# A change to a kernel

A Trainium2 kernel in raw Bass for eight cores. Each change is traced through the code before it is run; then its result is given, and at the end why.

## The inputs

The reference program's inputs, by name, type and shape, before any split over the cores:

~~~text
L0_attn_x: float32 [8, 256, 128]
L0_attn_Wq: float32 [16, 64, 128]
L0_attn_Wk: float32 [16, 64, 128]
L0_attn_Wv: float32 [16, 64, 128]
L0_attn_Wo: float32 [128, 1024]
L0_attn_bo: float32 [128]
L0_ffn_Wqkv: float32 [6, 128, 3072]
L0_ffn_q_scale: float32 [6, 64]
L0_ffn_k_scale: float32 [6, 64]
L0_ffn_Wo: float32 [6, 1024, 128]
L0_ffn_ln_g: float32 [6, 128]
L0_ffn_ln_b: float32 [6, 128]
L0_ffn_W1: float32 [6, 128, 682]
L0_ffn_b1: float32 [6, 682]
L0_ffn_W2: float32 [6, 341, 128]
L0_ffn_b2: float32 [6, 128]
L0_c: float32 [8, 128]
L0_wmod: float32 [128, 768]
L1_attn_Wq: float32 [128, 1024]
L1_attn_Wk: float32 [128, 1024]
L1_attn_Wv: float32 [128, 1024]
L1_attn_Wo: float32 [1024, 128]
L1_ffn_w_gate: float32 [352, 128]
L1_ffn_w_up: float32 [352, 128]
L1_ffn_w_down: float32 [128, 352]
L1_c: float32 [8, 128]
L1_wmod: float32 [128, 768]
~~~

## The kernel

This version passes the check below. Parts that the changes do not touch are left out, as marked.

~~~python
from contextlib import ExitStack
import numpy as np
import concourse.bass as bass
from concourse import mybir
ALU = mybir.AluOpType
ACT = mybir.ActivationFunctionType
AX = mybir.AxisListType
F32 = mybir.dt.float32
BF16 = mybir.dt.bfloat16
P = 128
NCORES = 8
S = 256
DH = 64
PAIRS = 8
INNER = PAIRS * P
DEPTH = 6
WIN = 32
# ... lines 18 to 22 left out
FIRST = 8
# ... lines 24 to 27 left out
MASKED = -1.0e30
# ... lines 29 to 31 left out
QUADS = PAIRS // 2
ITEMS = DEPTH * 2 * QUADS
QUARTER = DH // 4
ROTARY_ORDER = np.concatenate([np.arange(a, a + QUARTER) for a in (0, DH // 2, QUARTER, 3 * QUARTER)])
PARTNERS = [(i + QUARTER) % WIN for i in range(WIN)]
class Chain:
    def __init__(self, e, sem, base):
        self.e, self.sem, self.base, self.n = e, sem, base, 0
# ... lines 40 to 43 left out
def build(nc, xT, cT, wmod, bo, w0, w1, wl, f1, f2, cols, tabs, mask, mats, wgu, wd, out):
    ctx = ExitStack()
    with ctx:
        def sb(name, shape, dt=F32):
            return ctx.enter_context(nc.sbuf_tensor(name, shape, dt))
        def sem(name):
            return ctx.enter_context(nc.semaphore(name))
# ... lines 51 to 62 left out
        MSK = sb("MSK", [P, 2, P])
        MSKB = sb("MSKB", [P, 2, 2 * P], BF16)
        MAT = sb("MAT", [P, 5, P])
        IDB = sb("IDB", [P, P], BF16)
# ... lines 67 to 77 left out
        lpt = sb("lpt", [P, 2, 4 * DH])
        lk = sb("lk", [P, PAIRS, WIN + S])
# ... lines 80 to 88 left out
        qkT = sb("qkT", [P, PAIRS, 2, S])
        vb = sb("vb", [P, PAIRS, 2, P])
# ... lines 91 to 96 left out
        rs = sb("rs", [P, 2, 16])
# ... lines 98 to 107 left out
        pe_ = share(2048, 2, 1024)
        pn = share(4096, 2, 1024)
# ... lines 110 to 127 left out
        s_mat = [sem("s_mat0"), sem("s_mat1")]
# ... lines 129 to 131 left out
        s_co = sem("s_co")
# ... lines 133 to 143 left out
        s_m = sem("s_m")
        s_qk = sem("s_qk")
        s_sq = sem("s_sq")
        s_ssq = sem("s_ssq")
        s_t1 = sem("s_t1")
        s_ln = sem("s_ln")
        s_rn = sem("s_rn")
        s_pz = sem("s_pz")
        s_kn = sem("s_kn")
        s_vev = sem("s_vev")
        s_sc = sem("s_sc")
        s_mx = sem("s_mx")
        s_nb = sem("s_nb")
        s_exp = sem("s_exp")
        s_rs = sem("s_rs")
        s_pn = sem("s_pn")
        s_pt = sem("s_pt")
        s_av = sem("s_av")
        s_oev = sem("s_oev")
        s_wo = sem("s_wo")
        s_wl = [sem("s_wl0"), sem("s_wl1")]
        s_wf = [sem("s_wf0"), sem("s_wf1")]
        s_lt = sem("s_lt")
        s_sh = sem("s_sh")
        s_t2 = sem("s_t2")
        s_add = sem("s_add")
        s_vp = sem("s_vp")
        f_mid = sem("f_mid")
        f_cen = sem("f_cen")
        f_sq = sem("f_sq")
        f_xg = sem("f_xg")
        f_var = sem("f_var")
        f_ln = sem("f_ln")
        f_rs = sem("f_rs")
        f_n = sem("f_n")
        f_h = sem("f_h")
        f_gate = sem("f_gate")
        f_a = sem("f_a")
        f_out = sem("f_out")
        g_qk = sem("g_qk")
        g_vp = sem("g_vp")
        g_qev = sem("g_qev")
        g_vev = sem("g_vev")
        g_sc = sem("g_sc")
        g_d = sem("g_d")
        g_mx = sem("g_mx")
        g_exp = sem("g_exp")
# ... lines 191 to 196 stand in the diff
        g_pta = sem("g_pta")
        g_ptv = sem("g_ptv")
        g_av = sem("g_av")
        g_oev = sem("g_oev")
        g_wo = sem("g_wo")
        g_res = sem("g_res")
        l_res = sem("l_res")
        n_cen = sem("n_cen")
        n_sq = sem("n_sq")
        n_var = sem("n_var")
        n_ln = sem("n_ln")
        n_rs = sem("n_rs")
        n_xn = sem("n_xn")
        n_h = sem("n_h")
        n_diag = sem("n_diag")
        s_idle = sem("s_idle")
        n_row = sem("n_row")
        f_ge = sem("f_ge")
        f_gu = sem("f_gu")
        f_y = sem("f_y")
        q_abs = sem("q_abs")
        q_sgn = sem("q_sgn")
        q_op = [sem("q_op0"), sem("q_op1")]
        q_sc = sem("q_sc")
        q_sp = sem("q_sp")
        q_q = sem("q_q")
        q_t = sem("q_t")
        q_wt = sem("q_wt")
        q_gu = sem("q_gu")
        q_silu = sem("q_silu")
        q_mul = sem("q_mul")
        q_ev = sem("q_ev")
        q_y = sem("q_y")
        q_res = sem("q_res")
        COUNTERS = [g_av, g_d, g_exp, g_mx, g_oev, g_pn, g_pta, g_ptv, g_qev, g_qk, g_res, g_sc, g_tp,
                    g_vev, g_vp, g_w, g_wo, g_f]
        MEAN, CENTRE, ONES, IDN, HEADS2 = (MAT[:, i, :] for i in range(5))
        B_LN = 1
        B_EARLY = 0, 4
        HALVES = slice(0, HALF), slice(HALF, S)
        def keep_warm(e, bank, times):
            for _ in range(times):
                e.matmul(PS[:, bank, 0:P], idle[:, :], idle[:, :], start=True, stop=True)
# ... lines 240 to 253 left out
        def ln_apply(e, call, k, scale, offset, c=slice(0, S)):
            g, o = MOD[:, k, scale:scale + 1], MOD[:, k, offset:offset + 1]
            e.wait_ge(n_rs, call + 1)
            e.scalar_tensor_tensor(out=xc[:, c], in0=PS[:, B_LN, c], scalar=g, in1=xq[:, c],
                                   op0=ALU.mult, op1=ALU.mult).then_inc(n_xn, 1)
# ... lines 259 to 261 left out
            else:
                for h in range(2):
                    r = slice(h * DH, (h + 1) * DH)
                    i = e.tensor_scalar(XS[r, 0, h:h + S], xc[r, :], o[r, :], None, ALU.add)
                i.then_inc(n_h, 1)
        def rows_dve(e):
            for i, j in enumerate((4, 3)):
                x = e.tensor_scalar(diag[:, i, :], IDN, MOD[:, 1, j:j + 1], float(P), ALU.mult, ALU.mult)
# ... lines 270 to 292 left out
        def tokens_dve(e):
            e.wait_ge(n_rs, 5)
            for j, c in enumerate(HALVES):
                i = e.scalar_tensor_tensor(out=xc[:, c], in0=PS[:, B_LN, c], scalar=dev[:, j:j + 1], in1=rows[:, 0, :],
                                           op0=ALU.mult, op1=ALU.mult)
# ... lines 298 to 301 left out
        def mod_pe(e, k, columns, bank):
# ... lines 303 to 305 left out
            i.then_inc(s_m, 1)
        def mod_dve(e, chain, k, bank, a, b):
            chain(e.tensor_copy(MOD[:, k, a:b], PS[:, bank, a:b]))
            for j in range(a, b):
                g = MOD[:, k, j:j + 1]
                sg, ab = MT[:, 0:1, j // 3], MT[:, 1:2, j // 3]
                if j % 3 == 1:
                    chain(e.tensor_scalar(g, g, 1.0, None, ALU.add))
                if j % 3 == 2:
                    e.tensor_scalar(sg, g, 0.0, 2.0, ALU.is_ge, ALU.mult)
                    chain(e.scalar_tensor_tensor(out=ab, in0=g, scalar=-1.0, in1=g, op0=ALU.mult, op1=ALU.max))
                    e.tensor_scalar(sg, sg, -1.0, None, ALU.add)
                    chain(e.tensor_scalar(ab, ab, 0.25, None, ALU.max))
                    chain(e.tensor_tensor(g, sg, ab, ALU.mult))
        NS, LAST = PAIRS, 12
        HEADS = [(i // 2, slice(i % 2 * DH, (i % 2 + 1) * DH), slice(i * WIN, (i + 1) * WIN)) for i in range(4)]
        BY_VECTOR = 2
# ... lines 323 to 326 left out
        def steps(e, base, stages, beside=None):
            for s in range(NS + LAST):
                for stage, lag in stages:
                    if 0 <= s - lag < NS:
# ... lines 331 to 336 left out
        def rounds(order, after=()):
            for r in range(2 * DEPTH + 4):
                for stage, times, offset in order:
# ... lines 340 to 346 left out
        def local_pe(e):
# ... lines 348 to 365 left out
            def project_v(n):
                l, j, g = place(n)
                if g % 2 == 0:
# ... lines 369 to 376 left out
                    for b in range(4):
                        a = j * HALF + b * WIN
                        for i, (c, r, q) in enumerate(HEADS):
                            m = e.matmul(PS[q, B_V, b * P:(b + 1) * P].rearrange("p (a d) -> p a d", a=2),
                                         XS[:, l % 2, a:a + WIN], wv[:, i, :, :], start=True, stop=True)
                    m.then_inc(s_vp, 1)
            def norms(n):
# ... lines 384 to 389 left out
                for u in range(4):
                    for c, r, q in HEADS:
                        a = c * HALF + u * WIN
                        i = e.matmul(PS[q, B_NORM, 2 * HALF + u:2 * HALF + u + 1], sq[:, p, a:a + WIN],
                                     ONES[:, r.start:r.start + 1], start=True, stop=True)
                i.then_inc(s_ssq, 1)
            def scores(n):
# ... lines 397 to 401 left out
                e.matmul(PS[:, B_SCORE, 0:4 * DH], IDB[:, :], MSKB[:, j, :], start=True, stop=False,
                         skip_group_check=True)
                for u in range(4):
                    for c, r, q in HEADS:
                        a = j * HALF + u * WIN
                        i = e.matmul(PS[q, B_SCORE, u * DH:(u + 1) * DH],
                                     qk[r, p, c * HALF + u * WIN:c * HALF + (u + 1) * WIN],
                                     lk[r, 2 * g + c, a:a + 2 * WIN],
                                     start=False, stop=(u == 3), skip_group_check=True)
                i.then_inc(s_sc, 1)
            def values(n):
# ... lines 413 to 420 left out
                blocks_ = [(j, b, b * DH + WIN, DH if b < 3 else WIN, b * WIN) for b in range(4)]
                if j:
                    blocks_.append((0, 3, 0, WIN, 0))
                for s, (k, b, a, w, o) in enumerate(blocks_):
                    d = b * 4 * DH + g * DH
                    for c, r, q in HEADS:
                        i = e.matmul(PS[r, B_VALUES[c], o:o + w], lv_[q, l % 2, k, d:d + DH], lpt[q, p, a:a + w],
# ... lines 428 to 505 left out
        def local_act(e):
# ... lines 507 to 531 left out
            def exps(n, h):
# ... lines 533 to 538 left out
                for u in (2 * h, 2 * h + 1):
                    x = e.activation(pe_[:, p, u * DH:(u + 1) * DH], PS[:, B_SCORE, u * DH:(u + 1) * DH],
# ... lines 541 to 552 left out
                    e.wait_ge(s_wo, n - 1)
                a, b = B_VALUES
                e.activation(ot[:, p, :].rearrange("p (c n) -> p c n", c=2), PS[:, a:b + 1, 0:HALF],
                             ACT.Copy).then_inc(s_oev, 1)
            def spread(f):
                e.wait_ge(f_cen, f + 1)
                e.activation(c2[:, :], PS[:, B_FFN, 0:HALF], ACT.Square).then_inc(f_sq, 1)
            def deviation(f):
                e.wait_ge(f_var, f + 1)
                e.activation(rstd[:, :], PS[:, B_FFN, 0:HALF], ACT.Ln, bias=KC[:, 2:3]).then_inc(f_ln, 1)
                e.wait_ge(f_ln, f + 1)
                e.activation(rstd[:, :], rstd[:, :], ACT.Exp, scale=-0.5).then_inc(f_rs, 1)
            def gate_table(f):
                e.preload_act_table_set("gelu_and_others")
            def gates(f):
                l = f // 2
                e.wait_ge(f_gate, f + 1)
                if f:
                    e.wait_ge(f_gu, 3 * f)
                for i, (o, w) in enumerate(FCH):
                    b = l * NV + C_B1G + i
                    e.activation(ga[0:w, i, :], PS[0:w, B_FFN, i * HALF:(i + 1) * HALF], ACT.Gelu,
                                 bias=CO[0:w, b:b + 1]).then_inc(f_ge, 1)
                e.preload_act_table_set("natural_log_exp_and_others")
            def half_square(n):
                ln_square(e, 2, HALVES[0])
            def half_deviation(n):
                ln_deviation(e, 2, HALVES[0])
            def evac_early(t):
                e.wait_ge(s_early, t + 1)
                e.activation(qkT[:, t, :, 0:HALF],
                             PS[:, B_EARLY[t % 2], 0:2 * HALF].rearrange("p (i n) -> p i n", i=2), ACT.Copy)
                e.activation(vb[:, t, 0, :], PS[:, B_EARLY[t % 2], 2 * HALF:3 * HALF], ACT.Copy).then_inc(s_eev, 1)
            def magnitudes(n):
                e.wait_ge(s_add, ITEMS)
                quant_act(e, 2 + n)
                quant_sign(e, 2 + n)
            rounds([
                (norms, 4, -1), (exps_high, 4, -2), (evac_v, 4, -1), (evac_early, 8, -2), (evac, 4, -3),
                (squares, 4, 0), (magnitudes, 2, 0), (exps_low, 4, -1), (norms, 4, 0), (half_square, 1, 0),
                (exps_high, 4, -1), (evac_early, 8, -1), (evac_v, 4, 0), (half_deviation, 1, 0), (evac, 4, -2),
                (evac_early, 8, 0), (squares, 4, 1), (exps_low, 4, 0), (norms, 4, 1), (exps_high, 4, 0),
                (evac_v, 4, 1), (evac, 4, -1), (evac_early, 8, 1), (magnitudes, 2, 1), (squares, 4, 2),
                (exps_low, 4, 1), (exps_high, 4, 1), (evac_early, 8, 2), (spread, 1, -1), (norms, 4, 2),
# ... lines 597 to 603 stand in the diff
                if n >= 2:
                    e.wait_ge(s_add, n - 1)
                e.stream_shuffle(rt[:, p, :], PS[:, p, :], PARTNERS).then_inc(s_sh, 1)
            def rotary(n):
                l, j, g = place(n)
                p = n % 2
                e.wait_ge(s_sq, n + 1)
                if n % (2 * QUADS) == 0:
                    e.wait_ge(s_lt, 4 * (l + 1))
                table = LT[:, l % 2, 0:2, j * HALF:(j + 1) * HALF].unsqueeze(2).broadcast_to([P, 2, 2, HALF])
                e.tensor_tensor(t1[:, p, :].rearrange("p (i c n) -> p i c n", i=2, c=2),
                                PS[:, p, :].rearrange("p (i c n) -> p i c n", i=2, c=2), table,
                                ALU.mult).then_inc(s_t1, 1)
            def keys(n):
                l, j, g = place(n)
                p = n % 2
                e.wait_ge(s_rn, n + 1)
                if n >= 4:
                    e.wait_ge(s_exp, n - 3)
                e.tensor_scalar(rq[:, n % 4, :], rn[:, p, 2 * HALF:2 * HALF + 4], 1e12, None, ALU.min)
                e.wait_ge(s_add, n + 1)
                e.scalar_tensor_tensor(out=lk[:, 2 * g:2 * g + 2, WIN + j * HALF:WIN + (j + 1) * HALF],
                                       in0=rn[:, p, 0:2 * HALF].rearrange("p (c n) -> p c n", c=2), scalar=1e12,
                                       in1=qk[:, p, 2 * HALF:4 * HALF].rearrange("p (c n) -> p c n", c=2),
                                       op0=ALU.min, op1=ALU.mult).then_inc(s_kn, 1)
            def maxima(n):
                p = n % 2
                e.wait_ge(s_sc, n + 1)
                top = PS[:, B_SCORE, 4 * DH:4 * DH + 4]
                e.tensor_reduce(top, PS[:, B_SCORE, 0:4 * DH].rearrange("p (u k) -> p u k", u=4),
                                AX.X, ALU.max).then_inc(s_mx, 1)
                e.wait_ge(s_mx, n + 1)
                e.scalar_tensor_tensor(out=nb[:, p, :], in0=top, scalar=-1.0, in1=rq[:, n % 4, :],
                                       op0=ALU.mult, op1=ALU.mult).then_inc(s_nb, 1)
            def sums(n):
                p = n % 2
                e.wait_ge(s_exp, n + 1)
                if n >= 2:
                    e.wait_ge(s_pn, n - 1)
                e.reciprocal(rs[:, p, 0:4], sm[:, p, 0:4]).then_inc(s_rs, 1)
            def turn(n):
                p = n % 2
                e.wait_ge(s_pn, n + 1)
                if n >= 2:
                    e.wait_ge(s_av, n - 1)
                e.transpose(lpt[:, p, :], pn[:, p, 0:4 * DH]).then_inc(s_pt, 1)
            def middle(f):
                l, j = divmod(f, 2)
                e.wait_ge(s_wo, (f + 1) * QUADS)
                if f:
                    e.wait_ge(f_cen, f)
                for h in range(2):
                    r, a = slice(h * DH, (h + 1) * DH), j * HALF + h
                    i = e.tensor_tensor(RM[r, a:a + HALF], PS[r, B_WO, 0:HALF], XS[r, l % 2, a:a + HALF], ALU.add)
                i.then_inc(f_mid, 1)
            def gains(f):
                l = f // 2
                e.wait_ge(f_sq, f + 1)
                e.tensor_scalar(xg[:, :], PS[:, B_FFN, 0:HALF], CO[:, l * NV + C_G:l * NV + C_G + 1], None,
                                ALU.mult).then_inc(f_xg, 1)
            def normed(f):
                l = f // 2
                e.wait_ge(f_rs, f + 1)
                e.tensor_tensor(xg[:, :], xg[:, :], rstd[:, :], ALU.mult).then_inc(f_n, 1)
                e.wait_ge(f_n, f + 1)
                e.tensor_scalar(hl[:, :], xg[:, :], CO[:, l * NV + C_B:l * NV + C_B + 1], None,
                                ALU.add).then_inc(f_h, 1)
            def gated(f):
                l = f // 2
                e.wait_ge(f_a, f + 1)
                for i, (o, w) in enumerate(FCH):
                    b = l * NV + C_B1A + i
                    e.wait_ge(f_ge, 3 * f + i + 1)
                    if f:
                        e.wait_ge(f_y, f)
                    e.scalar_tensor_tensor(out=hg[0:w, i, :], in0=PS[0:w, B_V, i * HALF:(i + 1) * HALF],
                                           scalar=CO[0:w, b:b + 1], in1=ga[0:w, i, :],
                                           op0=ALU.add, op1=ALU.mult).then_inc(f_gu, 1)
            def finish(f):
                l, j = divmod(f, 2)
                e.wait_ge(f_y, f + 1)
                for h in range(2):
                    r, a = slice(h * DH, (h + 1) * DH), j * HALF + h
                    out = XS[r, (l + 1) % 2, a:a + HALF] if l + 1 < DEPTH else R[r, j * HALF:(j + 1) * HALF]
                    i = e.scalar_tensor_tensor(out=out, in0=PS[r, B_FFN, 0:HALF],
                                               scalar=CO[r, l * NV + C_B2:l * NV + C_B2 + 1],
                                               in1=RM[r, a:a + HALF], op0=ALU.add, op1=ALU.add)
                i.then_inc(f_out, 1)
            def join(n):
                e.wait_ge(f_out, 2 * DEPTH - 1 + n)
                c = HALVES[n]
                e.scalar_tensor_tensor(out=X[:, c], in0=R[:, c], scalar=MOD[:, 0, 5:6], in1=X[:, c],
# ... lines 696 to 701 stand in the diff
                    e.wait_ge(s_sc, ITEMS)
                for o in range(4 * n, 4 * n + 4):
                    quant(e, 2 + o // OPS, o % OPS)
            rounds([
# ... lines 706 to 712 stand in the diff
                (gated, 1, -1), (turn, 4, 1), (finish, 1, -1), (join, 2, 1), (keys, 4, 3)],
                (quantize, join, half_apply))
        def rotary_table(e, l, i):
            if l >= 2:
                e.wait_ge(s_t1, (l - 1) * 2 * QUADS)
            c = l * NV + (C_QS, C_KS, C_QSR, C_KSR)[i]
            e.tensor_scalar(LT[:, l % 2, i, :], TAB[:, i, :], CO[:, c:c + 1], None, ALU.mult).then_inc(s_lt, 1)
        def local_pool(e):
            def table(n):
                if n >= 4:
                    rotary_table(e, n // 4, n % 4)
            def rotated(n):
                l, j, g = place(n)
                p = n % 2
                if n % (2 * QUADS) == 0:
                    e.wait_ge(s_lt, 4 * (l + 1))
                e.wait_ge(s_sh, n + 1)
                table = LT[:, l % 2, 2:4, j * HALF:(j + 1) * HALF].unsqueeze(2).broadcast_to([P, 2, 2, HALF])
                x = rt[:, p, :].rearrange("p (i c n) -> p i c n", i=2, c=2)
                e.tensor_tensor(x, x, table, ALU.mult).then_inc(s_t2, 1)
            def add(n):
                p = n % 2
                e.wait_ge(s_t1, n + 1)
                e.wait_ge(s_t2, n + 1)
                if n >= 2:
                    e.wait_ge(s_sc, n - 1)
                e.tensor_tensor(qk[:, p, :], t1[:, p, :], rt[:, p, :], ALU.add).then_inc(s_add, 1)
            def divide(n):
                p = n % 2
                e.wait_ge(s_rs, n + 1)
                if n >= 2:
                    e.wait_ge(s_pt, n - 1)
                e.tensor_tensor(pn[:, p, 0:256].rearrange("p (g k) -> p g k", g=4),
                                pe_[:, p, 0:256].rearrange("p (g k) -> p g k", g=4),
                                rs[:, p, 0:4].unsqueeze(2).broadcast_to([P, 4, DH]), ALU.mult).then_inc(s_pn, 1)
            def signs(n):
                quant_pool(e, 2 + n)
            rounds([
                (rotated, 4, 0), (add, 4, 0), (table, 2, 4), (divide, 4, -1), (rotated, 4, 1), (add, 4, 1),
                (table, 2, 5), (signs, 2, 0), (divide, 4, 0), (rotated, 4, 2), (signs, 2, 1), (add, 4, 2),
                (divide, 4, 1), (rotated, 4, 3), (add, 4, 3), (divide, 4, 2)],
                (signs,))
        def score_bank(k, n, j):
# ... lines 756 to 758 left out
        def block_pe(e, k):
            new = slice(k * HALF, S)
            def project(t, n):
                if t == 0:
                    e.wait_ge(n_h, 3 * k + 1)
                    if k:
                        e.wait_ge(s_eev, PAIRS)
# ... lines 766 to 787 left out
            def scores(t, n):
# ... lines 789 to 793 left out
                for j in range(2):
                    for h in range(2):
                        r = slice(h * DH, (h + 1) * DH)
# ... lines 797 to 800 left out
            def turn(t, n):
                p = t % 2
                e.wait_ge(g_pn, FIRST + n + 1)
                e.wait_ge(g_pta, FIRST + n)
                e.wait_ge(g_ptv, FIRST + n)
                for h in range(2):
                    for kt in range(2):
                        for j in range(2):
                            o = kt * S + j * P
                            c = (2 * h + j) * S + kt * P
                            i = e.transpose(PS[:, 4 + h, o:o + P], pn[:, p, c:c + P], IDN)
                i.then_inc(g_tp, 1)
            def values(t, n):
# ... lines 814 to 817 left out
                for h in range(2):
                    for kt in range(2):
                        i = e.matmul(PS[h * DH:(h + 1) * DH, 6, 0:S],
                                     vb[:, t, kt, h * DH:(h + 1) * DH], pt[:, p, h, kt, :],
                                     start=(kt == 0), stop=(kt == 1), skip_group_check=True)
                i.then_inc(g_av, 1)
            def project_out(t, n):
# ... lines 825 to 828 left out
                i = e.matmul(PS[:, 7, 0:S], WB[:, 3 * INNER + t * P:3 * INNER + (t + 1) * P],
                             ot[:, p, :], start=(t == 0), stop=(t == NS - 1))
# ... lines 831 to 834 left out
            order = ([(scores, 1), (project, 0), (project_v, 0), (project_out, 6), (values, 4), (turn, 3)],
                     [(scores, 1), (project_v, 0), (project, 0), (project_out, 7), (values, 5), (turn, 4)])[k]
            steps(e, k * NS, order, fill)
        def block_act(e, k):
            new = slice(k * HALF, S)
            def evac_qk(t, n):
                e.wait_ge(g_qk, FIRST + n + 1)
                if k:
                    e.wait_ge(g_vp, FIRST + n + 1)
                    e.wait_ge(g_sc, FIRST + 2 * (n - PAIRS + 1))
# ... lines 845 to 852 left out
                e.wait_ge(g_exp, FIRST + n - 1)
                e.activation(s1[:, t % 2, 0:2 * S], PS[:, 2, :], ACT.Copy).then_inc(g_cp, 1)
            def evac_v(t, n):
                e.wait_ge(g_vp, FIRST + n + 1)
                e.wait_ge(g_av, FIRST + n - 7)
                if k:
                    e.wait_ge(g_qk, FIRST + n + 1)
                e.activation(vb[:, t, k:, :], new_values(k).rearrange("p (j d) -> p j d", d=P),
                             ACT.Copy).then_inc(g_vev, 1)
            def exps(t, n):
                p = t % 2
                e.wait_ge(g_d if k else g_mx, FIRST + (2 * n + 2 if k else n + 1))
                e.wait_ge(g_pn, FIRST + n - 1)
                e.wait_ge(g_w, FIRST + n - 1)
                if k == 0:
                    for g in range(4):
                        i = e.activation(pe_[:, p, g * S:(g + 1) * S], s1[:, p, g * S:(g + 1) * S],
                                         ACT.Exp, bias=nb[:, p, g:g + 1], scale=-SC0 * FILL,
                                         accum_out=sm[:, p, g:g + 1])
                    i.then_inc(g_exp, 1)
                else:
                    a, d = (v[:, p, :].rearrange("p (g k) -> p g k", k=4)[:, :, 1:4] for v in (al, dl))
                    e.wait_ge(g_dl, n - PAIRS + 1)
                    e.activation(a, d, ACT.Exp, scale=DH ** -0.5)
                    e.activation(pe_[:, p, :], s1[:, p, :], ACT.Exp,
                                 scale=DH ** -0.5).then_inc(g_exp, 1)
            def evac_pt(t, n):
                p = t % 2
                e.wait_ge(g_tp, FIRST + n + 1)
                e.wait_ge(g_av, FIRST + n - 1)
                e.activation(pt[:, p, 0, :, :].rearrange("p a n -> p (a n)"), PS[:, 4, :],
                             ACT.Copy).then_inc(g_pta, 1)
                if k and t < PAIRS - BY_VECTOR:
                    e.activation(pt[:, p, 1, :, :].rearrange("p a n -> p (a n)"), PS[:, 5, :],
                                 ACT.Copy).then_inc(g_ptv, 1)
            def evac_o(t, n):
                p = t % 2
                e.wait_ge(g_av, FIRST + n + 1)
                e.wait_ge(g_wo, FIRST + n - 1)
                e.activation(ot[:, p, :], PS[:, 6, 0:S], ACT.Copy).then_inc(g_oev, 1)
            def magnitudes(s):
                if s in WEIGHTS_ABS:
                    quant_act(e, WEIGHTS_ABS.index(s))
                    quant_sign(e, WEIGHTS_ABS.index(s))
# ... lines 897 to 902 stand in the diff
            def soft(t, n):
                p = t % 2
                chain = Chain(e, s_cs, before * SOFT[0] + (n - before) * SOFT[k])
                e.wait_ge(g_exp, FIRST + n - 1)
                if k == 0:
                    s1v = s1[:, p, :].rearrange("p (j n) -> p j n", j=2)
                    e.wait_ge(g_sc, FIRST + 2 * n + 2)
                    chain(e.tensor_scalar(s1v[:, 1, :], PS[:, 3, :], 0.0, None, ALU.is_equal))
                    e.wait_ge(g_cp, n + 1)
                    e.scalar_tensor_tensor(out=s1v[:, 0, :], in0=PS[:, 2, :], scalar=0.0, in1=s1v[:, 0, :],
                                           op0=ALU.is_equal, op1=ALU.subtract).then_inc(g_d, 1)
                    e.tensor_tensor(s1v[:, 1, :], s1v[:, 1, :], PS[:, 3, :], ALU.subtract).then_inc(g_d, 1)
                    e.wait_ge(g_d, FIRST + 2 * n + 2)
                    chain(e.tensor_reduce(mx[:, p, 0:4], s1[:, p, :].rearrange("p (g q) -> p g q", g=4),
                                          AX.X, ALU.min))
                    e.tensor_scalar(nb[:, p, :], mx[:, p, 0:4], SC0 * FILL, None, ALU.mult).then_inc(g_mx, 1)
                else:
                    for j in range(2):
                        e.wait_ge(g_sc, FIRST + 2 * n + j + 1)
                        i = e.tensor_reduce(bm[:, p, 8 * j:8 * j + 8],
                                            PS[:, score_bank(k, n, j), :].rearrange("p (g q) -> p g q", g=8),
                                            AX.X, ALU.max)
                    chain(i)
                    e.tensor_tensor_scan(mx[:, p, :], LIM[:, :], bm[:, p, :], 0.0, ALU.min, ALU.max).then_inc(g_mx, 1)
                    e.wait_ge(g_mx, FIRST + n + 1)
                    for j in range(2):
                        e.tensor_tensor(
                            s1[:, p, j * 512:(j + 1) * 512].rearrange("p (g q) -> p g q", g=8),
                            PS[:, score_bank(k, n, j), :].rearrange("p (g q) -> p g q", g=8),
                            mx[:, p, 8 * j:8 * j + 8].rearrange("p (g o) -> p g o", o=1)
                            .broadcast_to([P, 8, 64]), ALU.subtract).then_inc(g_d, 1)
                assert chain.n == SOFT[k]
            def weights(t, n):
                p = t % 2
                e.wait_ge(g_exp, FIRST + n + 1)
                e.wait_ge(g_pn, FIRST + n - 1)
                if k == 0:
                    e.reciprocal(rs[:, p, 0:4], sm[:, p, 0:4]).then_inc(g_w, 1)
                    return
                chain = Chain(e, s_cw, (n - before) * WGHT[k])
                chain(e.tensor_reduce(sm[:, p, :], pe_[:, p, :].rearrange("p (g q) -> p g q", g=16),
                                      AX.X, ALU.add))
                chain(e.tensor_tensor_scan(ls[:, p, :], al[:, p, :], sm[:, p, :], 0.0, ALU.mult, ALU.add))
                e.reciprocal(wt[:, p, :], ls[:, p, :]).then_inc(g_w, 1)
                assert chain.n == WGHT[k], chain.n
            def evac_pt(t, n):
                p = t % 2
                if k and t < PAIRS - BY_VECTOR:
                    return
                e.wait_ge(g_tp, FIRST + n + 1)
                e.wait_ge(g_av, FIRST + n - 1)
# ... lines 954 to 960 stand in the diff
                    e.tensor_tensor(pn[:, p, :].rearrange("p (g q) -> p g q", g=16),
                                    pe_[:, p, :].rearrange("p (g q) -> p g q", g=16),
                                    wt[:, p, :].unsqueeze(2).broadcast_to([P, 16, 64]), ALU.mult).then_inc(g_pn, 1)
            def residual(t, n):
                if t == NS - 1:
                    e.wait_ge(g_wo, FIRST + n + 1)
# ... lines 967 to 982 stand in the diff
                    v = [a[:, p, :].rearrange("p (g q) -> p g q", g=4) for a in (pn, pe_)]
                    f = rs[:, p, 0:4].rearrange("p (g o) -> p g o", o=1).broadcast_to([P, 4, S])
                else:
                    chain = Chain(e, s_cp, (n - before) * 3)
                    w, a, u = (v[:, p, :].rearrange("p (g k) -> p g k", k=4) for v in (wt, al, rs))
                    chain(e.tensor_tensor(u[:, :, 0:3], w[:, :, 0:3], a[:, :, 1:4], ALU.mult))
                    for i in (2, 1, 0):
                        j = e.tensor_tensor(w[:, :, i:i + 1], u[:, :, i:i + 1], w[:, :, i + 1:i + 2], ALU.mult)
                        if i:
                            chain(j)
                    j.then_inc(g_f, 1)
                    e.wait_ge(g_f, FIRST + n - before + 1)
                    v = [a[:, p, :].rearrange("p (g q) -> p g q", g=16) for a in (pn, pe_)]
                    f = wt[:, p, :].rearrange("p (g o) -> p g o", o=1).broadcast_to([P, 16, 64])
                if k and t >= PAIRS - BY_VECTOR:
                    return
                e.tensor_tensor(v[0], v[1], f, ALU.mult).then_inc(g_pn, 1)
            def steps_down(t, n):
                p = t % 2
                e.wait_ge(g_mx, FIRST + n + 1)
                m = mx[:, p, :].rearrange("p (g k) -> p g k", k=4)
                e.tensor_tensor(dl[:, p, :].rearrange("p (g k) -> p g k", k=4)[:, :, 1:4],
                                m[:, :, 0:3], m[:, :, 1:4], ALU.subtract).then_inc(g_dl, 1)
            def signs(s):
                if s in WEIGHTS_SIGN:
                    quant_pool(e, WEIGHTS_SIGN.index(s))
            order = ([(divide, 0)],
                     [(steps_down, 1), (divide, 2)])[k]
            steps(e, k * NS, order, signs if k == 0 else None)
        TOKENS, HIDDEN = 4, 6
        def job(n):
            if n < 3:
                return WG[:, n, :, :].rearrange("p k n -> p (k n)")
            return (WD, tok[:, 0:P], tok[:, P:S], hid[:, 0, :], hid[:, 1, :])[n - 3][:, :]
        def width(n):
            return QI if n == 3 or n >= HIDDEN else P if n >= TOKENS else S
        def blocks(x, n):
            return x[:, n % 2, 0:width(n)].rearrange("p (b q) -> p b q", q=BLOCK)
        def quant_act(e, n):
            x = job(n)
            if n < TOKENS:
                e.wait_ge(s_wq, 16 * 4)
            if n >= 2:
# ... lines 1026 to 1029 left out
        def quant_pool(e, n):
# ... lines 1031 to 1033 left out
            half = blk[:, n % 2, 2, 0:width(n) // BLOCK].unsqueeze(2).broadcast_to([P, width(n) // BLOCK, BLOCK])
            e.tensor_tensor(x, x, half, ALU.mult).then_inc(q_sp, 1)
        def quant(e, n, k):
# ... lines 1037 to 1043 left out
            if k == 1:
                e.wait_ge(done, before + 1)
                e.tensor_scalar(scale, scale, 1.0 / 6.0, 1e-12, ALU.mult, ALU.max).then_inc(done, 1)
            if k == 2:
                e.wait_ge(done, before + 2)
                e.tensor_scalar(half, scale, 0.5, None, ALU.mult).then_inc(q_sc, 1)
            if k == 3:
                e.reciprocal(inverse, scale).then_inc(done, 1)
            if k == 4:
                e.wait_ge(done, before + 3)
                e.tensor_tensor(blocks(mag, n), blocks(mag, n),
                                inverse.unsqueeze(2).broadcast_to([P, w // BLOCK, BLOCK]), ALU.mult).then_inc(done, 1)
# ... lines 1056 to 1058 left out
            if k == 6:
                e.tensor_scalar(t, a, 5.0, 2.0, ALU.is_gt, ALU.mult).then_inc(done, 1)
# ... lines 1061 to 1064 left out
            if k == 12:
                e.wait_ge(done, before + 11)
                e.scalar_tensor_tensor(out=c, in0=t, scalar=2.0, in1=c, op0=ALU.mult, op1=ALU.add).then_inc(done, 1)
            if k == 13:
                e.wait_ge(done, before + 12)
                e.wait_ge(q_sp, n + 1)
                e.tensor_tensor(job(n), c, sgn[:, p, 0:w], ALU.mult).then_inc(q_q, 1)
        def fp4_pe(e):
            e.wait_ge(q_q, TOKENS)
            for k in range(2):
                for i, (o, w) in enumerate(QCH):
                    x = e.transpose(PS[:, 4 + k, o:o + w], WG[0:w, i, k, :], IDN[0:w, 0:w])
            x.then_inc(q_t, 1)
            for i, (o, w) in enumerate(QCH):
                x = e.transpose(PS[0:w, 6, i * P:(i + 1) * P], WD[:, o:o + w], IDN)
            x.then_inc(q_t, 1)
            keep_warm(e, 0, 85)
            for j, c in enumerate(HALVES):
                e.wait_ge(q_q, TOKENS + j + 1)
                e.transpose(PS[:, 7, c], tok[:, c], IDN).then_inc(q_t, 1)
# ... lines 1085 to 1093 left out
            for j in range(2):
# ... lines 1095 to 1097 left out
                for i, (o, w) in enumerate(QCH):
                    x = e.transpose(PS[0:w, j, i * P:(i + 1) * P], hid[:, j, o:o + w], IDN)
# ... lines 1100 to 1136 left out
        def fp4_dve(e):
            def multiply(j):
                e.wait_ge(q_gu, 2 * j + 2)
                e.wait_ge(q_silu, j + 1)
                e.tensor_tensor(hid[:, j, :], PS[:, 4 + j, 0:QI], act_[:, j, :], ALU.mult).then_inc(q_mul, 1)
# ... lines 1142 to 1153 left out
            for j, c in enumerate(HALVES):
                e.wait_ge(q_y, j + 1)
                e.scalar_tensor_tensor(out=X[:, c], in0=PS[:, 6 + j, 0:P], scalar=MOD[:, 1, 5:6], in1=X[:, c],
                                       op0=ALU.mult, op1=ALU.add).then_inc(q_res, 1)
        block = ctx.enter_context(nc.Block())
        @block.sync
        def _(e):
            e.dma_start(X[:, :], xT).then_inc(s_x, 16)
            e.dma_start(MAT[:, 0:2, :], mats[:, 0:2, :]).then_inc(s_mat[0], 16)
# ... lines 1163 to 1178 left out
            e.dma_start(MAT[:, 2:5, :], mats[:, 2:5, :]).then_inc(s_mat[1], 16)
# ... lines 1180 to 1184 left out
            e.dma_start(CO[:, :], cols).then_inc(s_co, 16)
            e.dma_start(TAB[:, :, :], tabs).then_inc(s_co, 16)
            e.dma_start(MSK[:, :], mask).then_inc(s_co, 16)
# ... lines 1188 to 1191 left out
            e.wait_ge(g_wo, FIRST + NS)
# ... lines 1193 to 1204 left out
        def _(e):
            e.wait_ge(s_idle, 1)
            keep_warm(e, 0, 25)
            e.wait_ge(s_mat[0], 16)
# ... lines 1209 to 1212 left out
            e.wait_ge(s_m, 1)
            mod_pe(e, 0, (0, 1), 2)
            mod_pe(e, 0, (2, 3, 4, 5), 7)
            e.wait_ge(s_mat[1], 16)
# ... lines 1217 to 1244 left out
            ln_deviation(e, 1)
            local_act(e)
            ln_square(e, 3, HALVES[1])
            ln_deviation(e, 3, HALVES[1])
            rows_act(e)
            block_act(e, 1)
            tokens_act(e)
            fp4_act(e)
        @block.gpsimd
        def _(e):
            chain = Chain(e, s_pz, 0)
            chain(e.memset(lk[:, :, 0:WIN], 0.0))
            chain(e.memset(XS[DH:P, :, 0:1], 0.0))
            chain(e.memset(RM[DH:P, 0:1], 0.0))
            chain(e.memset(al[:, :, :], 0.0))
            chain(e.memset(LIM[:, :], BIG))
            chain(e.memset(LIM[:, 0:16:4], -BIG))
            chain(e.memset(WG[QCH[2][1]:P, 2, :, :], 0.0))
            assert chain.n == ZEROED
            e.wait_ge(s_co, 16 * 3)
            for i in range(4):
                rotary_table(e, 0, i)
            block_pool(e, 0)
            local_pool(e)
            block_pool(e, 1)
            fp4_pool(e)
        @block.vector
        def _(e):
            e.memset(idle[:, :], 0.0).then_inc(s_idle, 1)
            for i, v in enumerate((NFLOOR, NBIAS, LN_EPS)):
                x = e.memset(KC[:, i:i + 1], v)
            x.then_inc(s_kc, 1)
            chain = Chain(e, s_v, 0)
            e.wait_ge(s_c, 1)
            chain(e.tensor_scalar(CE[:, :], CE[:, :], 1.0, None, ALU.add))
            chain(e.reciprocal(CR[:, :], CE[:, :]))
            e.tensor_tensor(CE[:, :], CT[:, :], CR[:, :], ALU.mult).then_inc(s_m, 1)
            e.wait_ge(s_m, 2)
            mod_dve(e, chain, 0, 2, 0, 2)
            ln_apply(e, 0, 0, 1, 0)
            e.wait_ge(s_m, 3)
            mod_dve(e, chain, 0, 7, 2, 6)
            e.wait_ge(s_bo, 16)
            chain(e.tensor_tensor(BO[:, :], BO[:, :], MOD[:, 0, 2:3], ALU.mult))
# ... lines 1289 to 1302 stand in the diff
            tokens_dve(e)
            fp4_dve(e)
def _tables():
    half = np.arange(0, DH, 2, dtype=np.float32)
    inv = (np.float32(1.0) / np.float32(10000.0) ** (half / np.float32(DH))).astype(np.float32)
    tok = np.arange(S, dtype=np.float32)
    freq = np.concatenate([tok[:, None] * inv[None, :]] * 2, -1)
    base = ((half + np.float32(0.4 * DH)) / np.float32(1.4 * DH)).astype(np.float32)
    scale = (base[None, :] ** ((tok - S // 2) / (WIN // 2))[:, None]).astype(np.float32)
    scale = np.concatenate([scale, scale], -1)
    cos, sin = np.cos(freq), np.sin(freq)
    sign = np.where(np.arange(DH) < DH // 2, -1.0, 1.0).astype(np.float32)
    qk = np.float32(8.0)
    tabs = [cos * scale * qk, cos / scale, sin * scale * sign * qk, sin / scale * sign]
    return np.stack([np.tile(t.T[ROTARY_ORDER], (2, 1)) for t in tabs], 1).astype(np.float32)
def _mask():
    i, j = np.arange(WIN)[:, None], np.arange(2 * WIN)[None, :]
    band = np.where((j < i) | (j > i + WIN), MASKED, 0.0)
    m = np.zeros((4, WIN, 2, 2, 2 * WIN), np.float32)
    m[:] = band[None, :, None, None, :]
    m[0, :, 0, :, :WIN] = MASKED
    return m.reshape(P, 2, P)
def _mats():
    ones = np.kron(np.eye(2), np.ones((DH, DH)))
    mean = np.full((P, P), 1.0 / P)
    heads = np.tile(ones[:, ::DH], (1, DH))
    return np.stack([mean, np.eye(P) - mean, ones, np.eye(P), heads], 1).astype(np.float32)
def kernel(**inputs):
    import concourse.bacc as _bacc
    from concourse.bass_utils import run_bass_kernel_spmd as _run
    a = {k: np.asarray(v) for k, v in inputs.items()}
    def chunks(w):
        return w.reshape(-1, P, w.shape[-1]).transpose(1, 0, 2).reshape(P, -1)
    w0 = np.concatenate([a["L0_attn_W" + n].reshape(INNER, P).T for n in "qkv"]
                        + [chunks(a["L0_attn_Wo"].T)], 1)
    w1 = np.concatenate([a["L1_attn_W" + n] for n in "qkv"] + [chunks(a["L1_attn_Wo"])], 1)
    qk = a["L0_ffn_Wqkv"][:, :, :2 * INNER].reshape(DEPTH, P, 2 * INNER // DH, DH)[..., ROTARY_ORDER]
    wl = np.concatenate([qk.reshape(DEPTH, P, 2 * INNER), a["L0_ffn_Wqkv"][:, :, 2 * INNER:],
                         np.stack([chunks(w) for w in a["L0_ffn_Wo"]])], 2)
    cols = np.zeros((P, DEPTH, NV), np.float32)
    cols[:, :, C_G], cols[:, :, C_B], cols[:, :, C_B2] = (a["L0_ffn_" + n].T for n in ("ln_g", "ln_b", "b2"))
    for i, (o, w) in enumerate(FCH):
        cols[:w, :, C_B1A + i] = a["L0_ffn_b1"][:, o:o + w].T
        cols[:w, :, C_B1G + i] = a["L0_ffn_b1"][:, FI + o:FI + o + w].T
    for c, n in ((C_QS, "q_scale"), (C_KS, "k_scale")):
        v = a["L0_ffn_" + n].T
        cols[:, :, c] = np.concatenate([v[ROTARY_ORDER]] * 2)
        partner = np.concatenate([v[DH // 2:], v[:DH // 2]])
# ... lines 1351 to 1369 left out
~~~

## The check

Each version is built for the chip and then run in the instruction-level simulator with its race detector on. The run must end, and the outputs must be finite and agree with the reference within bounds. A version can fail by a data race, a semaphore race, a deadlock, NaN or inf, wrong values, a read of memory that it has not written, or a refusal by the build. The simulator fills memory that was never written with NaN and refuses most reads of bytes that still belong to an earlier tile.

## Change 1, to the kernel above

~~~diff
--- before.py
+++ after.py
@@ -191,6 +191,7 @@
         g_w = sem("g_w")
         g_f = sem("g_f")
         g_dl = sem("g_dl")
+        s_band = sem("s_band")
         g_cp = sem("g_cp")
         g_pn = sem("g_pn")
         g_tp = sem("g_tp")
@@ -597,7 +598,7 @@
                 (evac_early, 8, 3), (evac_v, 4, 2), (deviation, 1, -1), (gate_table, 1, -1), (squares, 4, 3),
                 (evac, 4, 0), (evac_early, 8, 4), (gates, 1, -1), (exps_low, 4, 2), (evac_early, 8, 5)],
                 (evac_early, magnitudes, half_square, half_deviation))
-        def local_dve(e):
+        def local_dve(e, chain):
             def partners(n):
                 p = n % 2
                 e.wait_ge(s_qk, n + 1)
@@ -696,6 +697,10 @@
                                        op0=ALU.mult, op1=ALU.add).then_inc(l_res, 1)
             def half_apply(n):
                 ln_apply(e, 2, 1, 1, 0, HALVES[0])
+            def second_mod(n):
+                if n == 0:
+                    e.wait_ge(s_m, 4)
+                    mod_dve(e, chain, 1, 7, 0, 6)
             def quantize(n):
                 if n == 0:
                     e.wait_ge(s_ssq, ITEMS)
@@ -706,7 +711,7 @@
                 (partners, 4, 0), (quantize, 7, -1), (sums, 4, -2), (join, 2, 0), (maxima, 4, -1), (rotary, 4, 0),
                 (quantize, 7, 0), (turn, 4, -2), (keys, 4, 0), (sums, 4, -1),
                 (partners, 4, 1), (half_apply, 1, 0), (maxima, 4, 0), (rotary, 4, 1), (turn, 4, -1),
-                (keys, 4, 1), (sums, 4, 0), (partners, 4, 2), (maxima, 4, 1),
+                (keys, 4, 1), (second_mod, 1, 0), (sums, 4, 0), (partners, 4, 2), (maxima, 4, 1),
                 (quantize, 7, 1), (quantize, 7, 2), (middle, 1, -1), (rotary, 4, 2), (turn, 4, 0),
                 (quantize, 7, 3), (sums, 4, 1), (gains, 1, -1), (quantize, 7, 4), (keys, 4, 2),
                 (partners, 4, 3), (normed, 1, -1), (maxima, 4, 2), (quantize, 7, 5), (rotary, 4, 3),
@@ -897,6 +902,15 @@
             order = ([(evac_v, 1), (copy_scores, 1), (evac_pt, 4), (evac_qk, 0), (exps, 2), (evac_o, 4)],
                      [(evac_qk, 0), (evac_v, 0), (evac_o, 5), (evac_pt, 4), (exps, 1)])[k]
             steps(e, k * NS, order, magnitudes if k == 0 else None)
+        def masks(e):
+            e.wait_ge(s_co, 16 * 3)
+            e.wait_ge(s_mat[1], 16)
+            for j in range(2):
+                e.tensor_copy(MSKB[:, j, :].rearrange("p (u k) -> p u k", u=4),
+                              MSK[:, 1:2, 0:DH].broadcast_to([P, 4, DH])).then_inc(s_band, 1)
+            e.wait_ge(s_band, 2)
+            e.memset(MSKB[:, 0, 0:WIN], MASKED)
+            e.tensor_copy(IDB[:, :], IDN)
         def block_dve(e, k):
             SOFT, WGHT = (2, 1), (0, 2)
             before = k * NS
@@ -954,7 +968,15 @@
                 e.tensor_copy(pt[:, p, 1, :, :].rearrange("p a n -> p (a n)"),
                               PS[:, 5, :]).then_inc(g_ptv, 1)
             def divide(t, n):
-                if t >= PAIRS - BY_VECTOR:
+                if k == 0:
+                    if t == PAIRS - 1:
+                        p = t % 2
+                        e.wait_ge(g_w, FIRST + n + 1)
+                        e.wait_ge(g_tp, FIRST + n)
+                        e.tensor_tensor(pn[:, p, :].rearrange("p (g q) -> p g q", g=4),
+                                        pe_[:, p, :].rearrange("p (g q) -> p g q", g=4),
+                                        rs[:, p, 0:4].unsqueeze(2).broadcast_to([P, 4, S]), ALU.mult).then_inc(g_pn, 1)
+                elif t >= PAIRS - BY_VECTOR:
                     p = t % 2
                     e.wait_ge(g_f, FIRST + n - before + 1)
                     e.wait_ge(g_tp, FIRST + n - 1)
@@ -967,16 +989,20 @@
                     e.scalar_tensor_tensor(out=X[:, :], in0=PS[:, 7, 0:S], scalar=MOD[:, k, 2:3], in1=X[:, :],
                                            op0=ALU.mult, op1=ALU.add).then_inc(g_res, 1)
             def quantize(s):
+                if s == NS + 1:
+                    masks(e)
                 for o in range(WEIGHTS_PER_STEP * (s - WEIGHTS_FROM), WEIGHTS_PER_STEP * (s - WEIGHTS_FROM + 1)):
                     if 0 <= o < 2 * OPS:
                         quant(e, o // OPS, o % OPS)
-            order = ([(residual, 7), (evac_pt, 3), (soft, 0), (weights, 1)],
+            order = ([(residual, 7), (evac_pt, 3), (soft, 0), (weights, 1), (divide, 1)],
                      [(divide, 3), (residual, 5), (soft, 0), (evac_pt, 4), (weights, 1)])[k]
             steps(e, k * NS, order, quantize if k == 0 else None)
         def block_pool(e, k):
             before = k * NS
             def divide(t, n):
                 p = t % 2
+                if k == 0 and t == PAIRS - 1:
+                    return
                 e.wait_ge(g_w, FIRST + n + 1)
                 e.wait_ge(g_tp, FIRST + n - 1)
                 if k == 0:
@@ -1289,14 +1315,7 @@
             chain(e.tensor_scalar(X[:, :], X[:, :], BO[:, :], None, ALU.add))
             block_dve(e, 0)
             ln_apply(e, 1, 0, 4, 3)
-            for j in range(2):
-                chain(e.tensor_copy(MSKB[:, j, :].rearrange("p (u k) -> p u k", u=4),
-                                    MSK[:, 1:2, 0:DH].broadcast_to([P, 4, DH])))
-            chain(e.memset(MSKB[:, 0, 0:WIN], MASKED))
-            e.tensor_copy(IDB[:, :], IDN)
-            e.wait_ge(s_m, 4)
-            mod_dve(e, chain, 1, 7, 0, 6)
-            local_dve(e)
+            local_dve(e, chain)
             rows_dve(e)
             ln_apply(e, 3, 1, 1, 0, HALVES[1])
             block_dve(e, 1)
~~~

### Trace

1. The diff, hunk by hunk.
- `s_band` is a new semaphore.
- `local_dve` takes `chain`.
- `second_mod` waits `s_m` 4 and runs `mod_dve(e, chain, 1, 7, 0, 6)`, touching PSUM bank 7, `MOD[:, 1]` and `MT`. It enters the round list as `(second_mod, 1, 0)`, after `(keys, 4, 1)`.
- `masks` fills `MSKB` and `IDB`, reading `MSK` and `IDN`, with waits on `s_co`, `s_mat[1]` and `s_band`.
- Vector's `divide` handles block 0, t = 7: `pe_`, `rs`, `pn` slot 1, `g_w`, `g_tp`, `g_pn`. `(divide, 1)` joins the order.
- `quantize` calls `masks` at s = 9.
- Pool's `divide` returns for k = 0, t = 7.
- The main vector program loses the mask block and the second modulation.

2. Does `masks` read before its DMAs land? `MSK` is the third of the printed `s_co` loads, each adding 16, and `e.wait_ge(s_co, 16 * 3)` asks for 48. Pool uses the same total for the tables. `IDN` is `MAT[:, 3]`, loaded by the `MAT[:, 2:5, :]` DMA on `s_mat[1]`. Both operands are covered by explicit waits.

3. Is the write order inside `masks` sound? Two copies write `MSKB[:, 0]` and `MSKB[:, 1]`, each adding 1 to `s_band`. `e.wait_ge(s_band, 2)` precedes the memset of `MSKB[:, 0, 0:WIN]`, so the overlapping write is ordered. The `IDB` copy writes another tensor. `steps` covers NS + LAST = 20 steps and calls the beside function at s = 9, so `masks` runs once and `s_band` ends at 2.

4. Do the readers see the finished mask? The reader is PE's local `scores`, through `IDB` and `MSKB`. The memset and the `IDB` copy carry no increment. Scores read `lk`, made by vector's `keys`, whose `s_kn` increment comes far later in the vector program. The wait lines of `scores` are left out, but `lk` must be awaited there. The Trainium skill, in "TensorE: Matmul & The Clock Gate", gives VectorE a strict FIFO queue. Many intervening vector instructions with semaphore waits also stand between, so the later increments cover these writes. `MSKB` and `IDB` are their own `sb` tensors, not overlays.

5. Are the operands of the moved divide ready? Block 0, t = 7, n = 7, p = 1. At step 8 vector runs `weights(7)`: it waits `g_exp` for 16, then `reciprocal(rs[:, 1, 0:4])` increments `g_w`. `divide(7)` then waits `g_w` for 8+7+1 = 16, so both `rs` and `pe_` are complete. Inputs and output are fp32 SBUF on 128 partitions starting in the same quadrant, legal on vector. `pn` slot 1 was last read by `turn(5)`; the wait `g_tp` 15 means `turn(6)` is complete, hence `turn(5)` as well.

6. Can the two producers of `g_pn` race? Pool makes n = 0..6, vector makes n = 7. Waiting `g_tp` 15 covers `turn(6)`, which itself waits `g_pn` for FIRST + 6 + 1 = 15, so pool's seventh increment has landed before vector's. Pool's next increment, n = 8, follows `g_w` 17, made by vector in block 1. The sequence has no ambiguous count.

7. Does vector's wait for `turn(6)` close a cycle? PE issues `turn(6)` at its step 9. It needs:
- `g_pn` 15 from pool, which needs `weights(6)` at vector step 7.
- `g_ptv` 14 from vector's `evac_pt(5)`, which has lag 3 and so runs at step 8; `(evac_pt, 3)` stands before `(divide, 1)`.
- `g_pta` 14 from ACT's `evac_pt(5)` at its step 9, needing only `turn(5)` and `g_av` 12.

Earlier on PE at step 9 are `project_out(3)` and `values(5)`. `values(5)` needs the evacuations of 5, already listed. `exps(7)`, which `weights(7)` awaits, is at ACT step 9 after `evac_pt(5)`; it waits `g_pn` 14 and `g_w` 14. None needs vector's divide 7. The PE fill is left out. On the printed lines there is no cycle. A middle trip, t = 3, does nothing on vector and remains on pool.

8. Was something ordered only by pool's old divide 7? Local pool work waits `s_sh`, `s_t1`, `s_t2` and `s_rs`, all produced by vector or derived from it after block 0. Local `exps` writes `pe_` after vector's `s_nb` path. The local `divide(1)` rewrites `pn` slot 1 only after local scores on PE, which lie behind `turn(7)` in PE program order. The new reader and writer on vector therefore precede every reuse.

9. Is block 1 unchanged? For k = 1 the new `elif t >= PAIRS - BY_VECTOR` keeps t = 6 and 7 on vector, and pool's early return needs k == 0. The counts agree.

10. When does `second_mod` run? The `rounds` body is partly left out; the entries (4,0), (4,1), (4,2), (4,3) read as n = times·r + offset. `second_mod` is not in the late list, so n = 0 occurs at r = 0, after `keys(1)`. Later trips do nothing. The readers of `MOD[:, 1]` seen are `half_apply`, `rows_dve`, `ln_apply(3)` and the later blocks, all later in vector's order. `ln_apply(1)` uses k = 0.

11. Can PE overwrite bank 7 before it is read? Ahead of `second_mod`, vector runs `partners(0)`, `rotary(0)`, `keys(0)`, `partners(1)`, `maxima(0)`, `rotary(1)`, `keys(1)`. `maxima(0)` demands `scores(0)`, so PE has used the qk banks 0 and 1, B_NORM, B_SCORE and possibly B_V. Values, output projection and feed-forward all hang on `s_pt` from `turn(0)`, which vector issues after `second_mod`; those banks are safe. B_NORM work waits for `s_sq`, which through `s_sh` needs `partners(0)`; that stood after the modulation in the passing code, so the move newly exposes B_NORM and B_SCORE, and possibly B_V. The numbers of these banks are left out; an overwrite would follow only if B_NORM, B_SCORE or B_V were 7.

12. Does waiting `s_m` 4 inside the round hang? The increment comes from PE's `mod_pe` for block 1 into bank 7, whose place is left out. It previously had to complete before any vector local work, hence with no dependence on that work. The later wait is weaker.

13. Does anything count `s_v`? The chain loses three increments and keeps its own `n`, so its waits remain self-consistent. No printed line on another engine waits for `s_v`.

14. Weighing: the divide hand-over closes on `e.wait_ge(g_tp, FIRST + n)`, and the mask work on its `s_band` and DMA waits. The riskiest new access is the delayed read of bank 7; for the value, projection and feed-forward banks it is closed by `turn` following `second_mod`, the residual doubt being the hidden numbers of B_NORM, B_SCORE and B_V. No fault follows from the printed lines, so the forecast is a pass.

Verdict before the run: it passes the check (chance of passing: 80 in 100).

### Result

The version passed the check. It also gave the right result on a Trainium2 chip.

## Why change 1 passed

A near version failed with a semaphore race:

~~~text
SemaphoreRace: DVE (I-7495) increments semaphore 176:g_pn from 15 to 16 and is not ordered after PE (I-435)'s wait for it >= 15, which can be met by Pool (I-6705) (incremented it to 15) and also by this update: on hardware the wait may pass after either.
~~~

From that version to this one:

~~~diff
--- before.py
+++ after.py
@@ -973,5 +973,5 @@
                         p = t % 2
                         e.wait_ge(g_w, FIRST + n + 1)
-                        e.wait_ge(g_tp, FIRST + n - 1)
+                        e.wait_ge(g_tp, FIRST + n)
                         e.tensor_tensor(pn[:, p, :].rearrange("p (g q) -> p g q", g=4),
                                         pe_[:, p, :].rearrange("p (g q) -> p g q", g=4),
~~~

The moved division gives `g_pn` two producers in block 0: Pool for n = 0 to 6 and Vector for n = 7. PE's `turn(6)` waits for `g_pn` 8+6+1 = 15, a count meant to be Pool's seventh increment.

The near version's Vector `divide` waited only for `g_tp` 8+7-1 = 14, that is for `turn(5)`. That freed `pn` slot 1, but left Vector's increment unordered against PE's wait for 15. The message names exactly this: DVE raises `g_pn` from 15 to 16, and PE's wait for 15 can be met by Pool's update or by this one. PE could then transpose `pn` slot 0 while Pool's division 6 is unfinished. Harm on a chip is possible, but no chip run of that version is shown.

`e.wait_ge(g_tp, FIRST + n)` asks for 15. `turn` increments `g_tp` only at its end, so 15 means that `turn(6)` has passed its own wait, which only Pool could then have met. Vector's increment can meet only later waits. The rule behind the message: an increment must be ordered after a wait that it could otherwise meet, or after the increments that this wait counts.

The stronger wait makes no cycle in the printed lines. `turn(6)` needs `g_ptv` 14, and in Vector's step 8 `(evac_pt, 3)` stands before `(divide, 1)`.

The trace in hindsight. The forecast was right. Step 6 decided it: it tied `g_tp` 15 to `turn(6)` and so to Pool's increment to 15. Step 5 closed the buffer reuse, and step 7 the cycle, with counts that hold on recount.



Steps 4, 7, 8, 10, 11 and 12 rest in part on left-out lines: the waits of local `scores`, PE's fill, the waits of `exps`, the body of `rounds`, the bank numbers, and the place of `mod_pe` for block 1. Step 11 left open whether B_NORM, B_SCORE or B_V is 7. The pass shows that the simulator found no conflict or early overwrite of bank 7, and no deadlock, without printing the bank's number. The chip's right result is evidence for its own run only.

To carry over. When one iteration's work moves to another engine but keeps incrementing the same semaphore, check that the new producer's increment is ordered after every consumer wait for a lower count, or after the old producer's increments that meet those waits (as `g_f` from Pool orders Vector's divisions in block 1); a wait that only frees the buffer slot can be one count short.
